# A change to a kernel

A Trainium2 kernel in raw Bass. Each change is traced through the code before it is run; then its result is given, and at the end why.

## The inputs

From the reference program:

~~~python
kernel_name = 'mk_decoder_postln_d1_seqx_r8_4095b5'
~~~

The reference program's inputs, by name, type and shape:

~~~text
x: float32 [64, 128, 128]
ctx_1024: float32 [64, 120, 128]
L0_attn_Wq: float32 [128, 128]
L0_attn_bq: float32 [128]
L0_attn_Wk: float32 [128, 128]
L0_attn_bk: float32 [128]
L0_attn_Wv: float32 [128, 128]
L0_attn_bv: float32 [128]
L0_attn_Wo: float32 [128, 128]
L0_attn_bo: float32 [128]
L0_xattn_ln_m_g: float32 [128]
L0_xattn_ln_m_b: float32 [128]
L0_xattn_ln_l_g: float32 [128]
L0_xattn_ln_l_b: float32 [128]
L0_xattn_Wq: float32 [128, 1024]
L0_xattn_Wkv: float32 [128, 2048]
L0_xattn_Wout: float32 [1024, 128]
L0_ffn_gate_w: float32 [8, 128]
L0_ffn_w_gate: float32 [8, 128, 176]
L0_ffn_w_up: float32 [8, 128, 176]
L0_ffn_w_down: float32 [8, 176, 128]
L0_ffn_sw_gate: float32 [128, 352]
L0_ffn_sw_up: float32 [128, 352]
L0_ffn_sw_down: float32 [352, 128]
~~~

## The kernel

This version passes the check below. Parts that the changes do not touch are left out, as marked.

~~~python
from contextlib import ExitStack
import concourse.bass as bass
from concourse import mybir
F32 = mybir.dt.float32
F32R = mybir.dt.float32r
ALU = mybir.AluOpType
ACT = mybir.ActivationFunctionType
AX = mybir.AxisListType.X
P = 128
EXPERTS = 8
B = 64
S = 128
D = 128
C = 120
H = 16
EPS = 1e-5
def wait(engine, semaphore, count):
    if not isinstance(count, int) or count > 0:
        engine.wait_ge(semaphore, count)
def wait_apart(engine, opened, *waits):
    waits = [(semaphore, count if isinstance(count, int) else engine.to_reg(count)) for semaphore, count in waits]
    engine.wait_ge(opened, 1)
    for semaphore, count in waits:
        wait(engine, semaphore, count)
def pipelined(engine, step, count=B, head=4, tail=4):
# ... lines 26 to 32 left out
def there(s, count=B):
    return not isinstance(s, int) or 0 <= s < count
def landed(s, parity):
    return (s - parity) * 8 + 16
class Room:
    def __init__(self, nc, stack, tag):
        self.nc, self.stack, self.tag = nc, stack, tag
    def sbuf(self, name, shape, dtype=F32):
        return self.stack.enter_context(self.nc.sbuf_tensor(f"{self.tag}_{name}", shape, dtype))
    def psum(self, name, shape):
        return self.stack.enter_context(self.nc.psum_tensor(f"{self.tag}_{name}", shape, F32))
    def sem(self, name):
        return self.stack.enter_context(self.nc.semaphore(f"{self.tag}_{name}"))
def constants(nc, ident, tri):
    with ExitStack() as stack:
        room = Room(nc, stack, "const")
# ... lines 49 to 52 left out
        def _(pool):
            nc.gpsimd.memset(ident[:], 0.0).then_inc(filled, 1)
            nc.gpsimd.memset(tri[:], 1.0).then_inc(filled, 1)
# ... lines 56 to 61 left out
class LaterWeights:
    def __init__(self, nc, stack, gains, w_q, w_kv, w_out, gate_w, w_gate, w_up, w_down, sw_gate, sw_up, sw_down):
        room = Room(nc, stack, "w")
        I = w_q.shape[1]
        F, FS = w_gate.shape[2], sw_gate.shape[1]
        FE = EXPERTS * F
        FA = FE + FS
# ... lines 69 to 75 left out
        self.rows = room.sbuf("rows", [P, 2, FA])
# ... lines 77 to 84 left out
    def load(self, sp):
        gains, w_q, w_kv, w_out, gate_w, w_gate, w_up, w_down, sw_gate, sw_up, sw_down = self.sources
        sp.dma_start(self.wq[:], w_q).then_inc(self.attention_loaded, 16)
        sp.dma_start(self.wkv[:], w_kv).then_inc(self.attention_loaded, 16)
        sp.dma_start(self.wo[:], w_out.rearrange("(j p) d -> p j d", p=P)).then_inc(self.attention_loaded, 16)
        for n, g in enumerate(gains):
            sp.dma_start(self.gain[:, n:n + 1], g.rearrange("(d o) -> d o", o=1)).then_inc(self.gains_loaded, 16)
        sp.dma_start(self.gw_rows[:], gate_w).then_inc(self.gate_loaded, 16)
        for n, (w, sw) in enumerate(((w_gate, sw_gate), (w_up, sw_up))):
            sp.dma_start(self.rows[:, n, 0:self.FE].rearrange("p (e f) -> p e f", f=self.F),
                         w.rearrange("e d f -> d e f")).then_inc(self.mlps_loaded, 16)
            sp.dma_start(self.rows[:, n, self.FE:self.FA], sw).then_inc(self.mlps_loaded, 16)
        full, at = self.FS // P, self.expert_blocks
        sp.dma_start(self.down[:, 0:at, :], w_down.rearrange("e f d -> (e f) d").rearrange("(n p) d -> p n d", p=P)
                     ).then_inc(self.down_loaded, 16)
        sp.dma_start(self.down[:, at:at + full, :], sw_down[0:full * P].rearrange("(n p) d -> p n d", p=P)
# ... lines 101 to 107 stand in the diff
    PAIRS = B // 2
    with ExitStack() as stack:
# ... lines 110 to 125 stand in the diff
        numden = room.sbuf("numden", [P, 2, NE, H])
# ... lines 127 to 167 stand in the diff
        def here(s):
            return there(s, PAIRS)
        def rows_of(dram, s, rows):
            return dram[bass.ds(s * 2, 2), rows, :].rearrange("b s d -> s b d")
        @block.sync
        def _(sp):
# ... lines 174 to 218 stand in the diff
                        k_u = qk[:, 1 - par, u, D:QK].rearrange("p (h d) -> p h d", h=H)
                        v_u = v[:, 1 - par, u].rearrange("p (h e) -> p e h", h=H)
                        nc.gpsimd.tensor_tensor(kv[:, u], k_u.unsqueeze(1).broadcast_to([P, E, H, E]),
                                                v_u.unsqueeze(3).broadcast_to([P, E, H, E]), ALU.mult
                                                ).then_inc(kv_ready, 1)
# ... lines 224 to 284 stand in the diff
                        dve.wait_ge(cum_psum, s2 * 2 + u + 1)
                        q_u = qk[:, par, u, 0:D].rearrange("p (o f) -> p o f", o=1).broadcast_to([P, E, D])
                        nc.vector.tensor_tensor(prod[:, u, 0:E].rearrange("p e h d -> p e (h d)"),
                                                ps_cum[:, u, :].rearrange("p (e f) -> p e f", e=E), q_u, ALU.mult
                                                ).then_inc(cum_taken, 1)
# ... lines 290 to 312 stand in the diff
                    wait(dve, x1_ready, (s3 - 1) * 2)
# ... lines 314 to 357 stand in the diff
            pe.wait_ge(w_loaded, 64)
            for n in range(4):
# ... lines 360 to 365 stand in the diff
                    wait(pe, turned_ready, t)
                if here(t):
                    pe.wait_ge(x_loaded[par], landed(t, par))
                    for u in range(2):
                        last = nc.tensor.transpose(ps_t[:, u * S:(u + 1) * S], x_rows[:, par, u, :], ident[:])
                if here(s3):
                    pe.wait_ge(att_ready, s3 + 1)
                    for u in range(2):
                        last = nc.tensor.transpose(ps_t[:, (2 + u) * S:(3 + u) * S],
                                                   att[:, u].rearrange("p h e -> p (h e)"), ident[:])
                if there(t, STEPS):
# ... lines 377 to 386 stand in the diff
                    pe.wait_ge(sum_ready, s3)
                if here(t):
                    for u in range(2):
                        last = nc.tensor.matmul(ps_vy[:, u * D:(u + 1) * D], turned[:, u, :], w[:, QK:3 * D],
                                                start=True, stop=True)
                if here(s3):
# ... lines 393 to 395 left out
                if there(t, STEPS):
                    last.then_inc(vy_psum, 1)
                if here(s1):
                    pe.wait_ge(qk_ready, s1 + 1)
                    wait(pe, den_taken, s1)
                    nc.tensor.matmul(ps_den[:, 0:2 * D], tri[:], qk[:, 1 - par, :, D:QK], start=True, stop=True
                                     ).then_inc(den_psum, 1)
                    for u in range(2):
                        pe.wait_ge(kv_ready, s1 * 2 + u + 1)
                        wait(pe, cum_taken, s1 * 2 - 1 + u)
                        flat = kv[:, u].rearrange("p e h d -> p (e h d)")
                        for n in range(2):
                            last = nc.tensor.matmul(ps_cum[:, u, n * 512:(n + 1) * 512], tri[:],
                                                    flat[:, n * 512:(n + 1) * 512], start=True, stop=True)
                        last.then_inc(cum_psum, 1)
            pipelined(pe, step, PAIRS, 4, 4)
def split_product(nc, out, stationary, moving, first=True, last=True):
# ... lines 413 to 419 stand in the diff
    KT = K // 2
    PAIRS = H // 2
    UNITS = 2 * PAIRS
    ROUNDS = B // 2
    with ExitStack() as stack:
        room = Room(nc, stack, "x")
# ... lines 426 to 430 left out
        nk = room.sbuf("nk", [KT, 2, 2, 2, D])
# ... lines 432 to 439 left out
        probT = room.sbuf("probT", [KT, 2, 2, 2, S])
        outT = room.sbuf("outT", [P, 2, 2, PAIRS // 2, S])
        hsum = room.sbuf("hsum", [P, 2, D])
        stat = room.sbuf("stat", [P, 2, 6])
# ... lines 444 to 450 stand in the diff
        ps_O = room.psum("ps_O", [P, 2, 512])
        ps_G = room.psum("ps_G", [P, 512])
# ... lines 453 to 459 stand in the diff
        kT_psum, kT_ready = room.sem("kT_psum"), room.sem("kT_ready")
        kT_hi_ready, kT_lo_ready = room.sem("kT_hi_ready"), room.sem("kT_lo_ready")
        G_psum, G_hi_ready, G_lo_ready = room.sem("G_psum"), room.sem("G_hi_ready"), room.sem("G_lo_ready")
# ... lines 463 to 467 left out
        sum_ready, stat_ready, mom_ready = room.sem("sum_ready"), room.sem("stat_ready"), room.sem("mom_ready")
        half_ready, vare_ready, rstd_ready = room.sem("half_ready"), room.sem("vare_ready"), room.sem("rstd_ready")
        xnew_ready, x2_ready = room.sem("xnew_ready"), room.sem("x2_ready")
        block = stack.enter_context(nc.Block())
        def rounds(engine, body):
            with engine.Fori(0, ROUNDS // 2) as i:
                for parity in range(2):
# ... lines 475 to 492 stand in the diff
            pool.wait_ge(half_ready, 1)
            pool.sem_inc(x2_ready, 2)
            def split_keys(n, par):
                wait_apart(pool, half_ready, (kT_ready, n + 1))
                nc.gpsimd.tensor_copy(kT_part[0][:, par], kT_full[:]).then_inc(kT_hi_ready, 1)
# ... lines 498 to 509 stand in the diff
                wait_apart(pool, half_ready, (xnew_ready, n + 1))
# ... lines 511 to 519 stand in the diff
            for k in range(2):
                pool.wait_ge(ones_ready, k + 1)
                nc.gpsimd.affine_select(out=view, in_=view, compare_op=ALU.not_equal, fill=1.0, base=-k * EXPERTS,
                                        pattern=[[-1, EXPERTS], [0, later.F]], channel_multiplier=1
                                        ).then_inc(ones_ready, 1)
            pool.wait_ge(ones_ready, 3)
            nc.gpsimd.tensor_copy(later.spread[:], built).then_inc(spread_ready, 1)
            pool.wait_ge(later.mlps_loaded, 64)
            for n, part in enumerate((later.gate_part, later.up_part)):
                nc.gpsimd.tensor_copy(part[0][:], later.rows[:, n, :]).then_inc(part_ready, 1)
# ... lines 530 to 536 left out
        def _(act):
            for n in range(4):
                act.wait_ge(wT_psum, n + 1)
                dst = (wqT, wkT)[n // 2]
                nc.scalar.copy(dst[:, n % 2 * 4:n % 2 * 4 + 4, :], ps_S[:, n % 2, :]).then_inc(wT_ready, 1)
# ... lines 542 to 545 left out
            act.wait_ge(later.attention_loaded, 48)
            nc.scalar.copy(wv_part[0][:], wkv[:, I:2 * I]).then_inc(wv_hi_ready, 1)
            def G_hi(n, pair):
                act.wait_ge(G_psum, n + 1)
                nc.scalar.copy(G_part[0][:, pair], ps_G[:]).then_inc(G_hi_ready, 1)
            def V_copy(n, hf, u, tile):
                act.wait_ge(V_psum, n + 1)
                nc.scalar.copy(V[:, hf, u, tile, :], ps_V[0:KT, :]).then_inc(V_ready, 1)
            def exponentials(n, k):
                act.wait_ge(max_ready, n + 1)
                for h in range(2):
                    nc.scalar.activation(prob[:, k, h, :], ps_S[:, k, h * K:(h + 1) * K], ACT.Exp,
                                         bias=nmax[:, k, h:h + 1], accum_out=total[:, k, h:h + 1]).then_inc(exp_ready, 1)
            def out_copy(u, hf, n):
                act.wait_ge(O_psum, n + 1)
                nc.scalar.copy(outT[:, u, hf], ps_O[:, u, :]).then_inc(outT_ready, 1)
            def body(r, par):
                unit = r * UNITS
                for s in range(UNITS):
                    act.wait_ge(T_psum, unit + s + 1)
                    nc.scalar.copy(probT[:, s % 2], ps_T[0:KT, s % 2, :]).then_inc(probT_ready, 1)
# ... lines 567 to 585 left out
        def _(dve):
# ... lines 587 to 592 left out
            dve.wait_ge(wv_hi_ready, 1)
            nc.vector.tensor_tensor(wv_part[1][:], wkv[:, I:2 * I], wv_part[0][:].bitcast(F32), ALU.subtract
                                    ).then_inc(wv_lo_ready, 1)
            dve.wait_ge(later.gains_loaded, 64)
            def keys(n):
                dve.wait_ge(kT_psum, n + 1)
                wait(dve, kT_lo_ready, n)
                rows = ps_V[:, 0:2 * K].rearrange("p (u k) -> p u k", u=2)
# ... lines 601 to 606 stand in the diff
                                        G_part[0][:, pair].bitcast(F32).rearrange("p h u q -> p (h u q)"), ALU.subtract
                                        ).then_inc(G_lo_ready, 1)
            def maxima(n, k):
# ... lines 610 to 619 left out
            def residual(r):
                dve.wait_ge(y_psum, r + 1)
                dve.wait_ge(x2_ready, r * 2 + 2)
                nc.vector.tensor_tensor(hsum[:].rearrange("p u d -> p (u d)"), ps_G[:, 0:2 * D],
                                        X[:, bass.ds(r * 2 * D, 2 * D)], ALU.add).then_inc(sum_ready, 1)
                dve.wait_ge(sum_ready, r + 2)
                for u in range(2):
                    nc.vector.bn_stats(stat[:, u, :], hsum[:, u, :]).then_inc(stat_ready, 1)
                for u in range(2):
                    wait_apart(dve, wv_hi_ready, (stat_ready, r * 2 + u + 1))
                    nc.vector.bn_aggr(mom[:, u, :], stat[:, u, :]).then_inc(mom_ready, 1)
            def body(r, par):
                unit = r * UNITS
                for s in range(UNITS):
                    if s:
                        normal(unit + s + 1, (s + 1) % 2)
# ... lines 636 to 646 stand in the diff
            dve.sem_inc(sum_ready, 1)
            for k in range(2):
                maxima(k, k)
# ... lines 650 to 653 left out
        def _(pe):
            pe.wait_ge(later.attention_loaded, 48)
# ... lines 656 to 671 left out
                                            wkT[odd:odd + DH, jj, :], start=True, stop=True)
                last.then_inc(M_psum, 1)
# ... lines 674 to 680 stand in the diff
                        last = nc.tensor.transpose(ps_V[:, at:at + KT], nk[:, par, u, tile, :], ident[0:KT, 0:KT])
                last.then_inc(kT_psum, 1)
            def make_G(pair, keys_par, j):
                for h in range(2):
                    last = split_product(nc, ps_G[:, h * 256:(h + 1) * 256], [m[:, 2 * j + h, :] for m in M_part],
                                         [k[:, keys_par, :, C:K] for k in kT_part])
# ... lines 687 to 700 left out
            def body(r, par):
                unit = r * UNITS
                for s in range(UNITS):
# ... lines 704 to 712 left out
                    if u == 0:
                        pe.wait_ge(G_lo_ready, r * PAIRS + ahead + 1)
# ... lines 715 to 718 left out
                    if u == 0:
                        if s == 0:
                            pe.wait_ge(sum_ready, r + 1)
# ... lines 722 to 743 left out
                pe.wait_ge(G_lo_ready, r * PAIRS + 10)
# ... lines 745 to 763 left out
GROUP = 4
# ... lines 765 to 767 left out
def experts(nc, X, ident, later, out):
    FE, FA = later.FE, later.FA
    NB = later.blocks
    NE = later.expert_blocks
    TOP = -16.0
    ROUTE_AT = 8
    STEPS = 21
# ... lines 775 to 777 left out
    rows_of = [min(P, FA - n * P) for n in range(NB)]
    with ExitStack() as stack:
        room = Room(nc, stack, "e")
# ... lines 781 to 787 left out
        shifted, score, rest, equal, order, first, second, both, picked = (
# ... lines 789 to 791 left out
        c_rows = room.sbuf("c_rows", [P, GROUP, 2 * EXPERTS], F32R)
# ... lines 793 to 799 left out
        stat = room.sbuf("stat", [P, GROUP, 6])
        mom = room.sbuf("mom", [P, GROUP, 2])
        vare = room.sbuf("vare", [P, GROUP])
        rstd = room.sbuf("rstd", [P, GROUP])
        half = room.sbuf("half", [P, GROUP])
# ... lines 805 to 811 left out
        half_ready = room.sem("half_ready")
# ... lines 813 to 822 left out
        sum_ready, stat_ready, mom_ready = room.sem("sum_ready"), room.sem("stat_ready"), room.sem("mom_ready")
        vare_ready, rstd_ready, result_ready = room.sem("vare_ready"), room.sem("rstd_ready"), room.sem("result_ready")
# ... lines 825 to 828 left out
        def here(s):
            return there(s, GROUPS)
# ... lines 831 to 842 left out
        def _(pool):
# ... lines 844 to 848 left out
            def hidden_lo(s, n):
                rows = rows_of[n]
# ... lines 851 to 873 left out
        def _(act):
# ... lines 875 to 881 left out
            def hidden_hi(s, n):
                rows = rows_of[n]
# ... lines 884 to 917 left out
        def _(dve):
# ... lines 919 to 955 left out
            def step(t, par):
                s1, s2 = t - 1, t - 2
                for n in range(NB):
# ... lines 959 to 961 left out
                    if here(s1):
                        rows = rows_of[n]
# ... lines 964 to 967 left out
                        first = act_up if n < NE else hidden
# ... lines 969 to 999 left out
                    if ROUTE_AT <= n and here(t):
                        blocks = NB - ROUTE_AT
                        if n == ROUTE_AT:
                            dve.wait_ge(score_ready, t + 1)
                            wait(dve, c_psum, t)
                        first_k, end_k = ((n + i - ROUTE_AT) * len(routing) // blocks for i in range(2))
                        for k in range(first_k, end_k):
                            back, operation = routing[k]
                            dve.wait_ge(routed, t * STEPS + k + 2 - back)
# ... lines 1009 to 1011 left out
        def _(pe):
            pe.wait_ge(later.gate_loaded, 16)
            nc.tensor.transpose(ps_m[:, 0:EXPERTS], later.gw_rows[:], ident[0:EXPERTS, 0:EXPERTS]).then_inc(gw_psum, 1)
            pe.wait_ge(gw_lo_ready, 1)
            pe.wait_ge(down_lo_ready, 2)
            def project_down(s, n):
                rows = rows_of[n]
# ... lines 1019 to 1023 left out
            def spread_weights(s, n, par):
                pe.wait_ge(cT_ready, s + 1)
                wait(pe, scaled_ready, s * NE + n - 1 if n else s * NE)
                nc.tensor.matmul(ps_c[:, n % 2, :], spread[:, n * P:(n + 1) * P], cT[:, par, :], start=True, stop=True
                                 ).then_inc(spread_psum, 1)
            def step(t, par):
                s1, s2 = t - 1, t - 2
                for n in range(NB):
                    if here(s1):
                        rows = rows_of[n]
                        xT = [x[:, 1 - par, :] for x in xT_part]
                        wait(pe, silu_ready, s1 * NB + n - 1)
# ... lines 1036 to 1039 left out
                        wait(pe, act_ready, s1 * NB + n - 1)
# ... lines 1041 to 1044 left out
                    if n == 0 and here(s1):
                        pe.wait_ge(routed, (s1 + 1) * STEPS)
# ... lines 1047 to 1052 left out
                    if n == LAG and here(s1):
                        wait(pe, yT_ready, s1)
                    if n >= LAG and here(s1):
                        project_down(s1, n - LAG)
                    if n == LAG and here(s2):
                        pe.wait_ge(yT_ready, s2 + 1)
                        wait(pe, lo_ready, s2 + 3 if not isinstance(s2, int) else min(s2 + 3, GROUPS))
# ... lines 1060 to 1062 left out
                    if n == 1 and here(t):
                        pe.wait_ge(x_ready, t + 1)
                        wait(pe, cT_ready, t)
# ... lines 1066 to 1068 left out
                    if n == 4 and here(t):
                        pe.wait_ge(lo_ready, t + 1)
                        wait(pe, sum_ready, t - 1)
                        split_product(nc, ps_m[0:EXPERTS, :], [g[:] for g in gw_part], [x[:, par, :] for x in xT_part]
                                      ).then_inc(logitT_psum, 1)
                    if n == 5 and here(t):
                        wait_apart(pe, down_lo_ready, (logitT_ready, t + 1))
                        for k in range(GROUP):
                            last = nc.tensor.transpose(ps_m[:, k * EXPERTS:(k + 1) * EXPERTS],
                                                       logitT[:, k * S:(k + 1) * S], ident[0:EXPERTS, 0:EXPERTS])
                        last.then_inc(logit_psum, 1)
# ... lines 1080 to 1086 stand in the diff
        tri = stack.enter_context(nc.sbuf_tensor("tri", [P, P], F32))
# ... lines 1088 to 1095 stand in the diff
          "L0_xattn_Wq", "L0_xattn_Wkv", "L0_xattn_Wout", "L0_ffn_gate_w", "L0_ffn_w_gate", "L0_ffn_w_up",
          "L0_ffn_w_down", "L0_ffn_sw_gate", "L0_ffn_sw_up", "L0_ffn_sw_down"]
def kernel(**inputs):
# ... lines 1099 to 1111 left out
~~~

## The check

Each version is built for the chip and then run in the instruction-level simulator with its race detector on. The run must end, and the outputs must be finite and agree with the reference within bounds. A version can fail by a data race, a semaphore race, a deadlock, NaN or inf, wrong values, a read of memory that it has not written, or a refusal by the build. The simulator fills memory that was never written with NaN and refuses most reads of bytes that still belong to an earlier tile.

## Change 1, to the kernel above

~~~diff
--- before.py
+++ after.py
@@ -101,7 +101,7 @@
                      ).then_inc(self.down_loaded, 16)
         sp.dma_start(self.down[0:self.FS - full * P, at + full, :], sw_down[full * P:self.FS]
                      ).then_inc(self.down_loaded, 16)
-def linear_attention(nc, X, nkv, ident, tri, x, ctx, weights, biases, later):
+def linear_attention(nc, X, lat, ident, tri, x, weights, biases, later):
     E = D // H
     NE = E + 1
     QK = 2 * D
@@ -110,16 +110,18 @@
         room = Room(nc, stack, "lin")
         w_rows = room.sbuf("w_rows", [P, 4, D])
         w = room.sbuf("w", [P, 4 * D])
-        b_qkv = room.sbuf("b_qkv", [P, 3 * D])
+        b_qk = room.sbuf("b_qk", [1, QK])
+        b_qk_part = [room.sbuf(f"b_qk_{n}", [1, QK], F32R) for n in ("hi", "lo")]
+        b_v = room.sbuf("b_v", [P, D])
+        ones = room.sbuf("ones", [1, P], F32R)
         b_o = room.sbuf("b_o", [P, D])
         x_rows = room.sbuf("x_rows", [P, 2, 2, D])
-        c_rows = room.sbuf("c_rows", [C, 2, 2, D])
         turned = room.sbuf("turned", [P, 4, S])
-        z = room.sbuf("z", [P, 2, 2, QK])
+        pos = room.sbuf("pos", [P, 2, 2 * QK])
         v = room.sbuf("v", [P, 2, 2, D])
-        mag = room.sbuf("mag", [P, 2, QK])
-        dec = room.sbuf("dec", [P, 2, QK])
-        log = room.sbuf("log", [P, 2, QK])
+        mag = room.sbuf("mag", [P, 2 * QK])
+        dec = room.sbuf("dec", [P, 2 * QK])
+        log = room.sbuf("log", [P, 2 * QK])
         qk = room.sbuf("qk", [P, 2, 2, QK])
         kv = room.sbuf("kv", [P, 2, E, H, E])
         prod = room.sbuf("prod", [P, 2, NE, H, E])
@@ -127,41 +129,37 @@
         inv = room.sbuf("inv", [P, 2, H])
         att = room.sbuf("att", [P, 2, H, E])
         res = room.sbuf("res", [P, 2, 2, D])
-        stat = room.sbuf("stat", [P, 4, 6])
-        mom = room.sbuf("mom", [P, 2, 4, 2])
-        square = room.sbuf("square", [P, 2, 6])
-        scale = room.sbuf("scale", [P, 2, 6])
-        shift = room.sbuf("shift", [P, 2, 6])
-        half = room.sbuf("half", [P, 6])
+        stat = room.sbuf("stat", [P, 2, 6])
+        mom = room.sbuf("mom", [P, 2, 2, 2])
+        square = room.sbuf("square", [P, 2, 4])
+        scale = room.sbuf("scale", [P, 2, 4])
+        shift = room.sbuf("shift", [P, 2, 4])
+        half = room.sbuf("half", [P, 4])
         nlat = room.sbuf("nlat", [P, 2, 2, D])
-        nctx = room.sbuf("nctx", [C, 2, 2, D])
         ps_t = room.psum("ps_t", [P, 512])
         ps_qk = room.psum("ps_qk", [P, 512])
         ps_vy = room.psum("ps_vy", [P, 512])
         ps_cum = room.psum("ps_cum", [P, 2, 1024])
         ps_den = room.psum("ps_den", [P, 512])
-        w_loaded, bqkv_loaded, bo_loaded = room.sem("w_loaded"), room.sem("bqkv_loaded"), room.sem("bo_loaded")
+        w_loaded, bqk_loaded, bvo_loaded = room.sem("w_loaded"), room.sem("bqk_loaded"), room.sem("bvo_loaded")
         res_loaded = [room.sem(f"res_loaded{n}") for n in range(4)]
         x_loaded = [room.sem(f"x_loaded{n}") for n in range(2)]
-        c_loaded = [room.sem(f"c_loaded{n}") for n in range(2)]
         lat_stored = [room.sem(f"lat_stored{n}") for n in range(2)]
-        ctx_stored = [room.sem(f"ctx_stored{n}") for n in range(2)]
         wT_psum, wT_ready = room.sem("wT_psum"), room.sem("wT_ready")
-        half_ready, mom_ready = room.sem("half_ready"), room.sem("mom_ready")
+        half_ready, ones_ready = room.sem("half_ready"), room.sem("ones_ready")
+        b_hi_ready, b_lo_ready = room.sem("b_hi_ready"), room.sem("b_lo_ready")
         t_psum, turned_ready = room.sem("t_psum"), room.sem("turned_ready")
         qk_psum, vy_psum = room.sem("qk_psum"), room.sem("vy_psum")
-        z_ready, v_ready = room.sem("z_ready"), room.sem("v_ready")
+        pos_ready, v_ready, vb_ready = room.sem("pos_ready"), room.sem("v_ready"), room.sem("vb_ready")
         mag_ready, dec_ready, log_ready = room.sem("mag_ready"), room.sem("dec_ready"), room.sem("log_ready")
         qk_ready, kv_ready = room.sem("qk_ready"), room.sem("kv_ready")
         den_psum, cum_psum = room.sem("den_psum"), room.sem("cum_psum")
         den_taken, cum_taken = room.sem("den_taken"), room.sem("cum_taken")
         numden_ready, inv_ready, att_ready = room.sem("numden_ready"), room.sem("inv_ready"), room.sem("att_ready")
         bias_added, sum_ready = room.sem("bias_added"), room.sem("sum_ready")
-        stat_ready = room.sem("stat_ready")
-        cstat_ready = room.sem("cstat_ready")
+        stat_ready, mom_ready = room.sem("stat_ready"), room.sem("mom_ready")
         square_ready, scale_ready, shift_ready = (room.sem(n) for n in ("square_ready", "scale_ready", "shift_ready"))
-        x1_ready, nlat_ready, nctx_ready = room.sem("x1_ready"), room.sem("nlat_ready"), room.sem("nctx_ready")
-        ymom_ready, cmom_ready = room.sem("ymom_ready"), room.sem("cmom_ready")
+        x1_ready, nlat_ready = room.sem("x1_ready"), room.sem("nlat_ready")
         block = stack.enter_context(nc.Block())
         QUART = B // 4
         STEPS = PAIRS + 3
@@ -174,45 +172,41 @@
             for n, weight in enumerate(weights):
                 sp.dma_start(w_rows[:, n, :], weight).then_inc(w_loaded, 16)
             def step(t, par):
-                s2, s5 = t - 2, t - 5
-                if here(s2):
-                    sp.wait_ge(nctx_ready, s2 * 2 + 2)
-                    sp.dma_start(rows_of(nkv, s2, slice(0, C)), nctx[:, par]).then_inc(ctx_stored[par], 16)
+                s5 = t - 5
                 if here(s5):
                     sp.wait_ge(nlat_ready, s5 * 2 + 2)
-                    sp.dma_start(rows_of(nkv, s5, slice(C, C + S)), nlat[:, 1 - par]).then_inc(lat_stored[1 - par], 16)
+                    sp.dma_start(rows_of(lat, s5, slice(0, S)), nlat[:, 1 - par]).then_inc(lat_stored[1 - par], 16)
                 if here(t):
                     wait(sp, t_psum, t - 1)
                     sp.dma_start(x_rows[:, par], rows_of(x, t, slice(0, S))).then_inc(x_loaded[par], 16)
-                    wait(sp, nctx_ready, t * 2 - 2)
-                    sp.dma_start(c_rows[:, par], rows_of(ctx, t, slice(0, C))).then_inc(c_loaded[par], 16)
                 if isinstance(t, int) and t == 5:
                     later.load(sp)
             pipelined(sp, step, PAIRS, 6, 6)
             for par in range(2):
                 sp.wait_ge(lat_stored[par], 16 * PAIRS // 2)
-                sp.wait_ge(ctx_stored[par], 16 * PAIRS // 2)
         @block.gpsimd
         def _(pool):
             nc.gpsimd.memset(half[:], -0.5).then_inc(half_ready, 1)
-            nc.gpsimd.memset(mom[:], 1.0).then_inc(half_ready, 1)
-            pool.wait_ge(half_ready, 2)
-            pool.wait_ge(bo_loaded, 16)
+            nc.gpsimd.memset(ones[:].bitcast(F32), 1.0).then_inc(ones_ready, 1)
+            pool.wait_ge(half_ready, 1)
+            pool.wait_ge(bvo_loaded, 32)
             for n in range(4):
                 pool.wait_ge(res_loaded[n], 16)
             def step(t, par):
-                s1 = t - 1
-                if there(s1, STEPS):
-                    pool.wait_ge(square_ready, s1 * 2 + 2)
-                    wait(pool, shift_ready, s1 * 2 - 2)
-                    wait(pool, x1_ready, (s1 - 4) * 2)
-                    nc.gpsimd.tensor_tensor(scale[:, 1 - par, :], square[:, 1 - par, :], half[:], ALU.pow
+                s1, s4 = t - 1, t - 4
+                if here(s4):
+                    pool.wait_ge(square_ready, s4 * 2 + 2)
+                    wait(pool, x1_ready, s4 * 2 - 2)
+                    nc.gpsimd.tensor_tensor(scale[:, par, :], square[:, par, :], half[:], ALU.pow
                                             ).then_inc(scale_ready, 1)
                 if here(s1):
                     pair = X[:, bass.ds(s1 * 2 * D, 2 * D)]
                     nc.gpsimd.tensor_tensor(pair.rearrange("p (b d) -> p b d", b=2), pair.rearrange("p (b d) -> p b d", b=2),
                                             b_o[:].unsqueeze(1).broadcast_to([P, 2, D]), ALU.add).then_inc(bias_added, 1)
                     pool.wait_ge(v_ready, s1 + 1)
+                    nc.gpsimd.tensor_tensor(v[:, 1 - par], v[:, 1 - par], b_v[:].unsqueeze(1).broadcast_to([P, 2, D]),
+                                            ALU.add).then_inc(vb_ready, 1)
+                    pool.wait_ge(vb_ready, s1 + 1)
                     pool.wait_ge(qk_ready, s1 + 1)
                     for u in range(2):
                         wait(pool, cum_psum, s1 * 2 - 1 + u)
@@ -224,61 +218,58 @@
             pipelined(pool, step, PAIRS, 6, 4)
         @block.scalar
         def _(act):
-            for n in range(3):
-                act.dma_start(b_qkv[:, n * D:(n + 1) * D],
-                              biases[n].rearrange("(o d) -> o d", o=1).broadcast_to([P, D])).then_inc(bqkv_loaded, 16)
-            act.dma_start(b_o[:], biases[3].rearrange("(o d) -> o d", o=1).broadcast_to([P, D])).then_inc(bo_loaded, 16)
+            for n in range(2):
+                act.dma_start(b_qk[:, n * D:(n + 1) * D], biases[n].rearrange("(o d) -> o d", o=1)
+                              ).then_inc(bqk_loaded, 16)
+            for b, n in ((b_v, 2), (b_o, 3)):
+                act.dma_start(b[:], biases[n].rearrange("(o d) -> o d", o=1).broadcast_to([P, D])
+                              ).then_inc(bvo_loaded, 16)
             for n in range(4):
                 act.dma_start(X[:, n * QUART * D:(n + 1) * QUART * D].rearrange("s (b d) -> s b d", d=D),
                               x[n * QUART:(n + 1) * QUART].rearrange("b s d -> s b d")).then_inc(res_loaded[n], 16)
             act.wait_ge(wT_psum, 1)
             nc.scalar.copy(w[:], ps_t[:]).then_inc(wT_ready, 1)
             def step(t, par):
-                s1, s3, s4 = t - 1, t - 3, t - 4
+                s3, s4 = t - 3, t - 4
                 if there(t, STEPS):
                     first, last = (0 if here(t) else 2), (4 if here(s3) else 2)
                     act.wait_ge(t_psum, t + 1)
                     nc.scalar.copy(turned[:, first:last, :], ps_t[:, first * S:last * S]).then_inc(turned_ready, 1)
-                if there(s1, STEPS):
-                    act.wait_ge(shift_ready, s1 * 2 + 2)
                 def normalise(out, rows, column, ready):
-                    height = C if column in (2, 3) else P
-                    nc.scalar.activation(out, rows, ACT.Identity, bias=shift[0:height, 1 - par, column:column + 1],
-                                         scale=scale[0:height, 1 - par, column:column + 1]).then_inc(ready, 1)
-                if here(s1):
-                    wait(act, ctx_stored[1 - par], landed(s1, 1 - par) - 16)
-                    for u in range(2):
-                        normalise(nctx[:, 1 - par, u, :], c_rows[:, 1 - par, u, :], 2 + u, nctx_ready)
+                    nc.scalar.activation(out, rows, ACT.Identity, bias=shift[:, par, column:column + 1],
+                                         scale=scale[:, par, column:column + 1]).then_inc(ready, 1)
                 if here(s4):
+                    act.wait_ge(shift_ready, s4 + 1)
                     wait(act, lat_stored[par], landed(s4, par) - 16)
                     for u in range(2):
-                        normalise(nlat[:, par, u, :], res[:, par, u, :], 4 + u, nlat_ready)
+                        normalise(nlat[:, par, u, :], res[:, par, u, :], 2 + u, nlat_ready)
                     for u in range(2):
                         normalise(X[:, bass.ds((s4 * 2 + u) * D, D)], res[:, par, u, :], u, x1_ready)
                 if here(t):
-                    act.wait_ge(z_ready, t + 1)
+                    act.wait_ge(qk_psum, t + 1)
                     wait(act, dec_ready, t)
-                    nc.scalar.activation(mag[:], z[:, par], ACT.Abs).then_inc(mag_ready, 1)
+                    nc.scalar.activation(mag[:], ps_qk[:], ACT.Abs).then_inc(mag_ready, 1)
+                    wait(act, qk_ready, t - 1)
+                    nc.scalar.activation(pos[:, par], ps_qk[:], ACT.Relu).then_inc(pos_ready, 1)
                     act.wait_ge(mag_ready, t + 1)
                     wait(act, log_ready, t)
                     nc.scalar.activation(dec[:], mag[:], ACT.Exp, scale=-1.0).then_inc(dec_ready, 1)
+                    act.wait_ge(vy_psum, t + 1)
+                    wait(act, kv_ready, t * 2 - 2)
+                    nc.scalar.copy(v[:, par].rearrange("p u d -> p (u d)"), ps_vy[:, 0:2 * D]).then_inc(v_ready, 1)
                     act.wait_ge(dec_ready, t + 1)
                     wait(act, qk_ready, t)
                     nc.scalar.activation(log[:], dec[:], ACT.Ln, bias=1.0).then_inc(log_ready, 1)
             pipelined(act, step, PAIRS, 4, 4)
         @block.vector
         def _(dve):
-            dve.wait_ge(bqkv_loaded, 48)
-            dve.wait_ge(half_ready, 2)
-            def stats(rows, source, first, ready):
-                for u in range(2):
-                    nc.vector.bn_stats(stat[0:rows, first + u, :], source(u)).then_inc(ready, 1)
-            def moments(rows, par, first, ready, s, done):
-                for u in range(2):
-                    wait_apart(dve, half_ready, (ready, s * 2 + u + 1))
-                    nc.vector.bn_aggr(mom[0:rows, par, first + u, :], stat[0:rows, first + u, :]).then_inc(done, 1)
+            dve.wait_ge(bqk_loaded, 32)
+            nc.vector.tensor_copy(b_qk_part[0][:], b_qk[:]).then_inc(b_hi_ready, 1)
+            dve.wait_ge(b_hi_ready, 1)
+            nc.vector.tensor_tensor(b_qk_part[1][:], b_qk[:], b_qk_part[0][:].bitcast(F32), ALU.subtract
+                                    ).then_inc(b_lo_ready, 1)
             def step(t, par):
-                s1, s2, s3 = t - 1, t - 2, t - 3
+                s1, s2, s3, s4 = t - 1, t - 2, t - 3, t - 4
                 if here(s2):
                     wait(dve, numden_ready, s2)
                     for u in range(2):
@@ -290,23 +281,18 @@
                     nc.vector.tensor_tensor(prod[:, :, E].rearrange("p u h d -> p u (h d)"),
                                             ps_den[:, 0:2 * D].rearrange("p (u f) -> p u f", u=2), qk[:, par, :, 0:D],
                                             ALU.mult).then_inc(den_taken, 1)
-                if there(s1, STEPS):
-                    dve.wait_ge(scale_ready, s1 + 1)
-                    wait(dve, x1_ready, (s1 - 4) * 2)
-                    for columns, rows in ((slice(0, 4), slice(0, 4)), (slice(4, 6), slice(0, 2))):
-                        nc.vector.scalar_tensor_tensor(shift[:, 1 - par, columns], mom[:, 1 - par, rows, 0], -1.0,
-                                                       scale[:, 1 - par, columns], ALU.mult, ALU.mult
-                                                       ).then_inc(shift_ready, 1)
+                if here(s4):
+                    dve.wait_ge(scale_ready, s4 + 1)
+                    wait(dve, x1_ready, s4 * 2 - 2)
+                    nc.vector.scalar_tensor_tensor(shift[:, par, :].rearrange("p (k u) -> p k u", k=2),
+                                                   mom[:, par, :, 0].unsqueeze(1).broadcast_to([P, 2, 2]), -1.0,
+                                                   scale[:, par, :].rearrange("p (k u) -> p k u", k=2), ALU.mult,
+                                                   ALU.mult).then_inc(shift_ready, 1)
                 if here(s1):
                     dve.wait_ge(log_ready, s1 + 1)
                     wait(dve, den_psum, s1 - 1)
-                    nc.vector.scalar_tensor_tensor(qk[:, 1 - par], z[:, 1 - par], 0.0, log[:], ALU.max, ALU.add
-                                                   ).then_inc(qk_ready, 1)
-                if here(t):
-                    dve.wait_ge(qk_psum, t + 1)
-                    nc.vector.tensor_tensor(z[:, par], ps_qk[:].rearrange("p (u f) -> p u f", u=2),
-                                            b_qkv[:, 0:QK].unsqueeze(1).broadcast_to([P, 2, QK]), ALU.add
-                                            ).then_inc(z_ready, 1)
+                    nc.vector.tensor_tensor(qk[:, 1 - par].rearrange("p u f -> p (u f)"), pos[:, 1 - par], log[:], ALU.add
+                                            ).then_inc(qk_ready, 1)
                 if here(s3):
                     dve.wait_ge(vy_psum, t + 1)
                     dve.wait_ge(bias_added, s3 + 1)
@@ -314,44 +300,33 @@
                     nc.vector.tensor_tensor(res[:, 1 - par], ps_vy[:, 2 * D:4 * D].rearrange("p (u f) -> p u f", u=2),
                                             X[:, bass.ds(s3 * 2 * D, 2 * D)].rearrange("p (u f) -> p u f", u=2), ALU.add
                                             ).then_inc(sum_ready, 1)
-                if here(t):
-                    dve.wait_ge(vy_psum, t + 1)
-                    wait(dve, kv_ready, t * 2 - 2)
-                    nc.vector.tensor_tensor(v[:, par], ps_vy[:, 0:2 * D].rearrange("p (u f) -> p u f", u=2),
-                                            b_qkv[:, QK:3 * D].unsqueeze(1).broadcast_to([P, 2, D]), ALU.add
-                                            ).then_inc(v_ready, 1)
                 if here(s3):
-                    wait_apart(dve, half_ready, (sum_ready, s3 + 1), (ymom_ready, s3 * 2))
-                    stats(P, lambda u: res[:, 1 - par, u, :], 0, stat_ready)
+                    wait_apart(dve, b_lo_ready, (sum_ready, s3 + 1), (mom_ready, s3 * 2))
+                    for u in range(2):
+                        nc.vector.bn_stats(stat[:, u, :], res[:, 1 - par, u, :]).then_inc(stat_ready, 1)
                 if here(s2):
                     dve.wait_ge(den_taken, s2 + 1)
                     wait(dve, att_ready, s2)
                     nc.vector.tensor_reduce(numden[:], prod[:], AX, ALU.add).then_inc(numden_ready, 1)
                 if here(s3):
-                    moments(P, par, 0, stat_ready, s3, ymom_ready)
-                if here(t):
-                    wait_apart(dve, half_ready, (c_loaded[par], landed(t, par)), (cmom_ready, t * 2))
-                    stats(C, lambda u: c_rows[:, par, u, :], 2, cstat_ready)
+                    for u in range(2):
+                        wait_apart(dve, b_lo_ready, (stat_ready, s3 * 2 + u + 1))
+                        nc.vector.bn_aggr(mom[:, 1 - par, u, :], stat[:, u, :]).then_inc(mom_ready, 1)
                 if here(s2):
                     dve.wait_ge(numden_ready, s2 + 1)
                     nc.vector.reciprocal(inv[:], numden[:, :, E, :]).then_inc(inv_ready, 1)
-                if here(t):
-                    moments(C, par, 2, cstat_ready, t, cmom_ready)
                 if here(s2):
                     dve.wait_ge(inv_ready, s2 + 1)
                     wait(dve, t_psum, t)
                     nc.vector.tensor_tensor(att[:].rearrange("p u h e -> p u e h"), numden[:, :, 0:E, :],
                                             inv[:].unsqueeze(2).broadcast_to([P, 2, E, H]), ALU.mult
                                             ).then_inc(att_ready, 1)
-                if there(t, STEPS):
-                    if here(s3):
-                        dve.wait_ge(ymom_ready, s3 * 2 + 2)
-                    if here(t):
-                        dve.wait_ge(cmom_ready, t * 2 + 2)
-                    nc.vector.tensor_scalar(square[:, par, 0:4], mom[:, par, :, 1], EPS, None, ALU.add
+                if here(s3):
+                    dve.wait_ge(mom_ready, s3 * 2 + 2)
+                    nc.vector.tensor_scalar(square[:, 1 - par, 0:2], mom[:, 1 - par, :, 1], EPS, None, ALU.add
                                             ).then_inc(square_ready, 1)
-                    nc.vector.tensor_scalar(square[:, par, 4:6], mom[:, par, 0:2, 1], 1.0 + EPS, EPS * EPS, ALU.mult,
-                                            ALU.add).then_inc(square_ready, 1)
+                    nc.vector.tensor_scalar(square[:, 1 - par, 2:4], mom[:, 1 - par, :, 1], 1.0 + EPS, EPS * EPS,
+                                            ALU.mult, ALU.add).then_inc(square_ready, 1)
             pipelined(dve, step, PAIRS, 6, 4)
         @block.tensor
         def _(pe):
@@ -360,6 +335,8 @@
                 last = nc.tensor.transpose(ps_t[:, n * D:(n + 1) * D], w_rows[:, n, :], ident[:])
             last.then_inc(wT_psum, 1)
             pe.wait_ge(wT_ready, 1)
+            pe.wait_ge(b_lo_ready, 1)
+            pe.wait_ge(ones_ready, 1)
             def step(t, par):
                 s1, s3 = t - 1, t - 3
                 if there(t, STEPS):
@@ -377,10 +354,12 @@
                     last.then_inc(t_psum, 1)
                     pe.wait_ge(turned_ready, t + 1)
                 if here(t):
-                    wait(pe, z_ready, t)
+                    wait(pe, pos_ready, t)
                     for u in range(2):
-                        last = nc.tensor.matmul(ps_qk[:, u * QK:(u + 1) * QK], turned[:, u, :], w[:, 0:QK],
-                                                start=True, stop=True)
+                        out = ps_qk[:, u * QK:(u + 1) * QK]
+                        nc.tensor.matmul(out, ones[:], b_qk_part[1][:], start=True, stop=False)
+                        nc.tensor.matmul(out, ones[:], b_qk_part[0][:], start=False, stop=False)
+                        last = nc.tensor.matmul(out, turned[:, u, :], w[:, 0:QK], start=False, stop=True)
                     last.then_inc(qk_psum, 1)
                     wait(pe, v_ready, t)
                 if there(s3 - 1, PAIRS):
@@ -413,7 +392,7 @@
     nc.tensor.matmul(out, stationary[0], moving[1], start=first, stop=False)
     nc.tensor.matmul(out, stationary[1], moving[0], start=False, stop=False)
     return nc.tensor.matmul(out, stationary[0], moving[0], start=False, stop=last)
-def cross_attention(nc, X, nkv, ident, later):
+def cross_attention(nc, X, lat, ctx, ident, later):
     DH = 64
     I = H * DH
     K = C + S
@@ -444,7 +423,11 @@
         mom = room.sbuf("mom", [P, 2, 2])
         vare = room.sbuf("vare", [P, 2])
         rstd = room.sbuf("rstd", [P, 2])
-        half = room.sbuf("half", [P, 1])
+        cstat = room.sbuf("cstat", [C, 2, 6])
+        cmom = room.sbuf("cmom", [C, 2, 2])
+        cvare = room.sbuf("cvare", [C, 2])
+        crstd = room.sbuf("crstd", [C, 2])
+        half = room.sbuf("half", [P, 2])
         xnew = room.sbuf("xnew", [P, 2, D])
         ps_S = room.psum("ps_S", [P, 2, 512])
         ps_T = room.psum("ps_T", [P, 2, 512])
@@ -453,7 +436,10 @@
         ps_V = room.psum("ps_V", [P, 512])
         ones_ready, spread_ready = room.sem("ones_ready"), room.sem("spread_ready")
         part_ready = room.sem("part_ready")
-        nk_loaded = [room.sem(f"nk_loaded{n}") for n in range(2)]
+        ctx_loaded = [room.sem(f"ctx_loaded{n}") for n in range(2)]
+        lat_loaded = [room.sem(f"lat_loaded{n}") for n in range(2)]
+        cstat_ready, cmom_ready, cvare_ready = room.sem("cstat_ready"), room.sem("cmom_ready"), room.sem("cvare_ready")
+        crstd_ready, ctx_ready = room.sem("crstd_ready"), room.sem("ctx_ready")
         wT_psum, wT_ready = room.sem("wT_psum"), room.sem("wT_ready")
         M_psum, M_hi_ready, M_lo_ready = room.sem("M_psum"), room.sem("M_hi_ready"), room.sem("M_lo_ready")
         wv_hi_ready, wv_lo_ready = room.sem("wv_hi_ready"), room.sem("wv_lo_ready")
@@ -475,18 +461,22 @@
                     body(i * 2 + parity, parity)
         @block.sync
         def _(sp):
-            def load(r, b, par):
-                for u in range(2):
-                    sp.dma_start(nk[:, par, u], nkv[bass.ds(b + u, 1)].rearrange("o (t k) d -> k (o t) d", t=2)
-                                 ).then_inc(nk_loaded[par], 16)
-            load(0, 0, 0)
-            load(1, 2, 1)
+            def load(b, par):
+                pair = bass.ds(b, 2)
+                sp.dma_start(nk[0:C, par, :, 0, :], ctx[pair].rearrange("b s d -> s b d")).then_inc(ctx_loaded[par], 16)
+                sp.dma_start(nk[C:KT, par, :, 0, :], lat[pair, 0:KT - C, :].rearrange("b s d -> s b d")
+                             ).then_inc(lat_loaded[par], 16)
+                sp.dma_start(nk[:, par, :, 1, :], lat[pair, KT - C:S, :].rearrange("b s d -> s b d")
+                             ).then_inc(lat_loaded[par], 16)
+            load(0, 0)
+            load(2, 1)
             with sp.Fori(1, ROUNDS // 2) as i:
                 for par in range(2):
                     sp.wait_ge(kT_psum, i * 2 + par - 1)
-                    load(i * 2 + par, i * 4 + par * 2, par)
-            sp.wait_ge(kT_psum, ROUNDS - 1)
-            load(ROUNDS, 0, 0)
+                    load(i * 4 + par * 2, par)
+            for par in range(2):
+                sp.wait_ge(kT_psum, ROUNDS - 1 + par)
+                load(par * 2, par)
         @block.gpsimd
         def _(pool):
             nc.gpsimd.memset(half[:], -0.5).then_inc(half_ready, 1)
@@ -498,12 +488,22 @@
                 pool.wait_ge(kT_hi_ready, n + 1)
                 nc.gpsimd.tensor_tensor(kT_part[1][:, par], kT_full[:], kT_part[0][:, par].bitcast(F32), ALU.subtract
                                         ).then_inc(kT_lo_ready, 1)
+            def normalise_context(n, par):
+                wait_apart(pool, half_ready, (cmom_ready, n * 2 + 2))
+                nc.gpsimd.tensor_scalar(cvare[:], cmom[:, :, 1], EPS, None, ALU.add).then_inc(cvare_ready, 1)
+                pool.wait_ge(cvare_ready, n + 1)
+                nc.gpsimd.tensor_tensor(crstd[:], cvare[:], half[0:C, :], ALU.pow).then_inc(crstd_ready, 1)
+                wait_apart(pool, half_ready, (crstd_ready, n + 1))
+                for u in range(2):
+                    rows = nk[0:C, par, u, 0, :]
+                    nc.gpsimd.tensor_scalar(rows, rows, cmom[:, u, 0:1], crstd[:, u:u + 1], ALU.subtract, ALU.mult
+                                            ).then_inc(ctx_ready, 1)
             def normalise(r, u):
                 n = r * 2 + u
                 wait_apart(pool, half_ready, (mom_ready, n + 1))
                 nc.gpsimd.tensor_scalar(vare[:, u:u + 1], mom[:, u, 1:2], EPS, None, ALU.add).then_inc(vare_ready, 1)
                 pool.wait_ge(vare_ready, n + 1)
-                nc.gpsimd.tensor_tensor(rstd[:, u:u + 1], vare[:, u:u + 1], half[:], ALU.pow).then_inc(rstd_ready, 1)
+                nc.gpsimd.tensor_tensor(rstd[:, u:u + 1], vare[:, u:u + 1], half[:, 0:1], ALU.pow).then_inc(rstd_ready, 1)
                 wait_apart(pool, half_ready, (rstd_ready, n + 1))
                 nc.gpsimd.tensor_scalar(xnew[:, u, :], hsum[:, u, :], mom[:, u, 0:1], rstd[:, u:u + 1], ALU.subtract,
                                         ALU.mult).then_inc(xnew_ready, 1)
@@ -511,9 +511,12 @@
                 nc.gpsimd.tensor_copy(X[:, bass.ds(n * D, D)], xnew[:, u, :]).then_inc(x2_ready, 1)
             def body(r, par):
                 split_keys(r + 1, 1 - par)
+                normalise_context(r + 2, par)
                 normalise(r, 0)
                 normalise(r, 1)
+            normalise_context(0, 0)
             split_keys(0, 0)
+            normalise_context(1, 1)
             built = outT[:].rearrange("p u n j q -> p (u n j q)")[:, 0:later.FE]
             view = built.rearrange("p (e f) -> p e f", f=later.F)
             nc.gpsimd.memset(built, 0.0).then_inc(ones_ready, 1)
@@ -601,6 +604,13 @@
                 nc.vector.tensor_scalar(kT_full[:, :, 0:C], rows[:, :, 0:C], gain[:, 0:1], gain[:, 1:2], ALU.mult, ALU.add)
                 nc.vector.tensor_scalar(kT_full[:, :, C:K], rows[:, :, C:K], gain[:, 2:3], gain[:, 3:4], ALU.mult, ALU.add
                                         ).then_inc(kT_ready, 1)
+            def context_moments(n, par):
+                wait_apart(dve, wv_hi_ready, (ctx_loaded[par], landed(n, par)), (ctx_ready, n * 2))
+                for u in range(2):
+                    nc.vector.bn_stats(cstat[:, u, :], nk[0:C, par, u, 0, :]).then_inc(cstat_ready, 1)
+                for u in range(2):
+                    wait_apart(dve, wv_hi_ready, (cstat_ready, n * 2 + u + 1))
+                    nc.vector.bn_aggr(cmom[:, u, :], cstat[:, u, :]).then_inc(cmom_ready, 1)
             def G_lo(n, pair):
                 dve.wait_ge(G_hi_ready, n + 1)
                 nc.vector.tensor_tensor(G_part[1][:, pair].rearrange("p h u q -> p (h u q)"), ps_G[:],
@@ -636,11 +646,15 @@
                     maxima(unit + s + 2, s % 2)
                     if s == 4:
                         keys(r + 1)
+                    if s == 5:
+                        context_moments(r + 2, par)
                     if s % 2 == 0:
                         G_lo(r * PAIRS + s // 2 + 2, s // 2 % 2)
                 normal(unit + UNITS + 1, 1)
                 residual(r)
+            context_moments(0, 0)
             keys(0)
+            context_moments(1, 1)
             for j in range(2):
                 G_lo(j, j)
             dve.wait_ge(G_lo_ready, 2)
@@ -674,7 +688,8 @@
             pe.wait_ge(M_lo_ready, 4)
             pe.wait_ge(wv_lo_ready, 1)
             def keys(n, par):
-                pe.wait_ge(nk_loaded[par], (n - par) * 16 + 32)
+                pe.wait_ge(ctx_ready, n * 2 + 2)
+                pe.wait_ge(lat_loaded[par], (n - par) * 16 + 32)
                 for u in range(2):
                     for tile in range(2):
                         at = u * K + tile * KT
@@ -1080,7 +1095,7 @@
             run(pe, step)
 def decoder(nc, x, ctx, Wq, bq, Wk, bk, Wv, bv, Wo, bo, m_g, m_b, l_g, l_b, xWq, xWkv, xWout,
             gate_w, w_gate, w_up, w_down, sw_gate, sw_up, sw_down, out):
-    nkv = nc.dram_tensor("normalised_keys", (B, C + S, D), F32, kind="Internal").ap()
+    lat = nc.dram_tensor("latents", (B, S, D), F32, kind="Internal").ap()
     with ExitStack() as stack:
         X = stack.enter_context(nc.sbuf_tensor("X", [P, B * D], F32))
         ident = stack.enter_context(nc.sbuf_tensor("ident", [P, P], F32))
@@ -1088,8 +1103,8 @@
         later = LaterWeights(nc, stack, (m_g, m_b, l_g, l_b), xWq, xWkv, xWout, gate_w, w_gate, w_up, w_down, sw_gate,
                              sw_up, sw_down)
         constants(nc, ident, tri)
-        linear_attention(nc, X, nkv, ident, tri, x, ctx, (Wq, Wk, Wv, Wo), (bq, bk, bv, bo), later)
-        cross_attention(nc, X, nkv, ident, later)
+        linear_attention(nc, X, lat, ident, tri, x, (Wq, Wk, Wv, Wo), (bq, bk, bv, bo), later)
+        cross_attention(nc, X, lat, ctx, ident, later)
         experts(nc, X, ident, later, out)
 INPUTS = ["x", "ctx_1024", "L0_attn_Wq", "L0_attn_bq", "L0_attn_Wk", "L0_attn_bk", "L0_attn_Wv", "L0_attn_bv",
           "L0_attn_Wo", "L0_attn_bo", "L0_xattn_ln_m_g", "L0_xattn_ln_m_b", "L0_xattn_ln_l_g", "L0_xattn_ln_l_b",
~~~

### Trace

1. Hunks in order.
- The `linear_attention` signature drops `nkv` and `ctx` and takes `lat`.
- Buffers: `b_qk`, `b_qk_part`, `b_v`, `ones` and `pos` are new. `z`, `c_rows` and `nctx` go. `stat`, `mom`, `square`, `scale` and `shift` shrink.
- SP: the context load and store go.
- Pool: `scale` is computed at `s4`, and the `b_v` add is done in place on `v` (`vb_ready`).
- ACT: Abs and Relu read `ps_qk`, and a copy reads `ps_vy[:, 0:2 * D]` into `v`.
- DVE: bias split, `shift` at `s4`, `qk = pos + log`; the `v` add is removed.
- PE: two bias matmuls go ahead of each q/k matmul.
- `cross_attention`: `nk` is loaded from `ctx` and `lat` (`ctx_loaded`, `lat_loaded`). Context moments run on DVE and in-place normalising on Pool. The final load becomes two loads.
- `decoder`: a DRAM tensor `lat` replaces `nkv`.

2. Bias path. `b_qk_part[1]` follows `dve.wait_ge(b_hi_ready, 1)`, and PE waits `b_lo_ready` 1 and `ones_ready` 1 before any use. Each 256-column half runs start=True, False, False. Does the second half's start spoil the first? It clears the bits of the whole bank, but the first half has already had its last matmul, so its data stays. `ones` is written through `.bitcast(F32)` and read as F32R. The value 1.0 is exact; whether the builder objects to that producer is not decided by the printed lines.

3. `ps_qk` and softplus. For t=0, ACT waits `qk_psum` 1 and does Abs then Relu; PE at t=1 waits `pos_ready` 1. ScalarE's queue is strict FIFO, and Abs precedes Relu. `pos[:, par]` at t=2 waits `qk_ready` 1, which is the reader of slot 0. At t=16 it waits 15, the reader of pair 14. `dec` and `log` keep their waits. max(z,0)+ln(1+exp(-|z|)) is unchanged in value.

4. Late layer norm. For s3=0 (t=3), `square[:, 0]` is written with two increments. Pool at t=4 waits `square_ready` 2 and writes `scale[:, 0]`; DVE at t=4 waits `scale_ready` 1; ACT waits `shift_ready` 1. Reuse by pair 2: DVE at t=5 passes `wait(dve, x1_ready, (s3 - 1) * 2)` = 2, so pair 0 is finished with `mom` and `square`. Pool and DVE at t=6 wait `x1_ready` 2 for `scale` and `shift`. The last, s4=31, comes at t=35, inside the tail of 4. Columns k*2+u match `normalise(..., 2 + u, ...)` and `u`. Closed.

5. Deadlock in this block? ACT at step t wants `shift_ready` from DVE step t. That follows DVE waits on PE step t-1 and Pool step t. Pool's `scale` there needs `square` from DVE step t-1. PE step t wants `v_ready` t, from ACT step t-1. All backward edges go to earlier work, so there is no cycle.

6. `v`. ACT writes `v[:, par]` after `kv_ready` t*2-2 (Pool done with pair t-2). Pool waits `v_ready`, adds, waits `vb_ready`, then builds `kv`. The SBUF side is ordered.

7. `ps_vy` is `[P, 512]` fp32, 2 KiB, one bank. Previously DVE alone read it. Now two engines read it:
- ACT: `act.wait_ge(vy_psum, t + 1)`, `wait(act, kv_ready, t * 2 - 2)`, copy of `ps_vy[:, 0:2 * D]`.
- DVE: `dve.wait_ge(vy_psum, t + 1)`, `bias_added` s3+1, `x1_ready` (s3-1)*2, reading `ps_vy[:, 2 * D:4 * D]`.
Is either held behind the other? At t=10: ACT wants `vy_psum` 11 and `kv_ready` 18; DVE wants `vy_psum` 11, `bias_added` 8 and `x1_ready` 12. The `x1_ready` value comes from ACT step 9, before ACT's copy of step 10. None names `v_ready` 11 or `sum_ready` 8, so the pair is unordered. The Trainium skill (PSUM page) says that ScalarE and VectorE touching one bank and quadrant at once raise `PSUM_COLLISION`, reads against reads and disjoint columns included. Steps 3 to 31 all have both readers. This is an unordered bank conflict on the chip; whether the detector counts two reads is open.

8. `nk` geometry. K=248, KT=124. Rows 0:120 of tile 0 come from `ctx`, rows 120:124 from latents 0:4, tile 1 from latents 4:128. This reproduces the old concatenation. `lat` is complete in DRAM, since SP waits `lat_stored` 256 on both parities before that block ends.

9. Context chain. For n=0: `ctx_loaded[0]` 16, two `bn_stats`, two `bn_aggr`, `cmom_ready` 2; Pool normalises in place, `ctx_ready` 2; PE `keys` waits 2 and `lat_loaded[0]` 32. For n=1 DVE waits `ctx_ready` 2, so `cstat` and `cmom` are free. At r=15, `context_moments(17, 1)` waits `ctx_loaded[1]` 144 and `ctx_ready` 34. Pool gave the latter in body 14, as `normalise_context(16)`. `half[0:C, :]` is written before `half_ready`. The starting order of Pool and DVE agrees, so there is no cycle.

10. Reloading. The load for n waits `kT_psum` n-1, so the transposes of pair n-2 are over. The tail does n=32 on `kT_psum` 31 and n=33 on `kT_psum` 32. PE's `keys` runs to n=32 at most: the Pool and DVE bodies consume `r + 1`, r up to 31. DVE and Pool run contexts to 33, so `ctx_loaded[1]` is waited for n=33.

11. Who waits for the `lat` DMAs of n=33? The only wait printed is `pe.wait_ge(lat_loaded[par], (n - par) * 16 + 32)`. On parity 1 its last value is n=31: 30*16+32 = 512. The tail load takes the semaphore to 544. `lat_loaded` is a new name, so unchanged left-out lines cannot wait on it. SP ends straight after `load(par * 2, par)`. Previously the single extra load, n=32, was consumed by PE's `keys(32)`.

12. Does another wait cover it? `ctx_loaded[1]` belongs to a different DMA, and the Trainium skill (DMA page) says DMAs on the same queue are not ordered; only the full completion semaphore tells. So two writes, `nk[C:KT, 1, :, 0, :]` and `nk[:, 1, :, 1, :]`, are outstanding with nothing ordered after them when the ExitStack frees `nk`. `experts` then allocates its own buffers, which may reuse those bytes, and may reuse the semaphore too. The exact addresses are not derivable from the printed lines. Whether the Block's end drains DMAs is not printed either.

13. Weighing. Values, counts and waits inside the loops trace correctly, so no wrong values or hang is expected. Two unordered places remain. First met is the `ps_vy` bank, read by ACT and DVE from pair step 3 on every schedule. Second is the unwaited latent load of n=33 against whatever `experts` puts in `nk`'s place. Both point to a data race; the second could surface instead as a semaphore race. The remaining hope for a pass is that the detector ignores read against read and the block's end settles the DMA. The forecast is a data race, with real doubt.

Verdict before the run: it fails with a data race (chance of passing: 36 in 100).

### Result

The version failed with a data race.

~~~text
PsumBankConflict: PSUM bank conflict (core 0): DVE READ(lin_ps_vy) and the earlier Activation READ(lin_ps_vy) both use PSUM bank 2, partitions 0-31, and nothing orders them: the earlier instruction is Activation instruction #32 and engine DVE is only synchronized with Activation instructions through #28.
Prior Instruction I-387 : ACT TensorCopy wait:S[lin_kv_ready]>=4 out=[dt.float32@lin_v_set+256:[[512, 128], [1, 256]]] in=[dt.float32@lin_ps_vy_set:[[512, 128], [1, 256]]]  update:S[lin_v_ready]++1
Current Instruction I-561 : DVE TensorTensor wait:S[lin_bias_added]>=1 out=[dt.float32@lin_res_set:[[512, 128], [1, 256]]] in=[dt.float32@lin_ps_vy_set+256:[[512, 128], [1, 256]], dt.float32@X_set:[[8192, 128], [1, 256]]] op=AluOpType.add  update:S[lin_sum_ready]++1
~~~

## Trying a fix

Step 7 found this: Activation I-387 copies `ps_vy` into `v`, DVE I-561 adds from bank 2, synchronized only through #28. The adder needs `v_ready` t + 1 while `here(t)`. Steps 11 and 12 name a separate gap, mended too: nobody waits for the last `lat_loaded[1]` count.

~~~diff
--- before.py
+++ after.py
@@ -296,4 +296,6 @@
                 if here(s3):
                     dve.wait_ge(vy_psum, t + 1)
+                    if here(t):
+                        dve.wait_ge(v_ready, t + 1)
                     dve.wait_ge(bias_added, s3 + 1)
                     wait(dve, x1_ready, (s3 - 1) * 2)
@@ -478,4 +480,5 @@
                 sp.wait_ge(kT_psum, ROUNDS - 1 + par)
                 load(par * 2, par)
+            sp.wait_ge(lat_loaded[1], ROUNDS * 16 + 32)
         @block.gpsimd
         def _(pool):
~~~

DVE now reads `ps_vy` after the copy of its step, and the next copy follows through `sum_ready` and `vy_psum`. The copy needs `shift_ready` from earlier in DVE's step and `kv_ready` from Pool's previous one, so no cycle appears. Steps 32 to 34 skip the wait, as `v_ready` ends at 32. SP's count of 544 equals 17 pairs of transfers. The risk is a fault that the first one hid in the later blocks; a pass is likely. Chance of passing: 83 in 100.

The patched version passed the check.

The run confirms that with both hunks in place the check passes; the patched version was not run on a chip. The `v_ready` wait cures the conflict. It also puts DVE's add behind what ACT's copy stands behind, `kv_ready` among it. ACT could instead wait for `sum_ready` before its copy. The `lat_loaded[1]` wait was not run alone, so its need is unproven.

## Why change 1 failed

Before the change both reads of `ps_vy` stood on DVE, in one queue, and moving the `v` copy to ACT lost that order.

The deciding rule is in the Trainium skill's PSUM page: two engines must not touch one bank and quadrant at once, reads included. That page measured ScalarE-read with VectorE-read raising `PSUM_COLLISION` and mostly wrong data, so on a chip the run could end with that error and wrong values whenever the two overlap.

The trace in hindsight. The forecast was right. Step 7 decided it: it set the waits of the two `ps_vy` readers side by side and found that "None names `v_ready` 11 or `sum_ready` 8". Its t=10 numbers recount correctly, and t=3 is the first step with both readers, as reported. The doubt in steps 7 and 13, whether the detector counts two reads, is settled: it does. The unwaited n=33 latent load of steps 11 and 12 was never shown as a fault by a run: the first run stopped before it, and the patched version already waits for 544 on `lat_loaded[1]`. Step 4's "tail of 4" and step 10's PE `keys` calls rested on left-out lines.

To carry over. When a change puts two accesses to one PSUM bank and quadrant on different engines, reads and disjoint columns included, look for a chain of waits that puts one behind the other; a shared wait on the matmul releases both and does not order them against each other.
